# A change to a kernel

A Trainium2 kernel in raw Bass. Each change is traced through the code before it is run; then its result is given, and at the end why.

## The inputs

From the reference program:

~~~python
kernel_name = 'mk_adaln_d2_jaxref_r4_f5a8ec'
~~~

The reference program's inputs, by name, type and shape:

~~~text
L0_attn_x: float32 [1, 2048, 512]
L0_attn_Wq: float32 [512, 512]
L0_attn_bq: float32 [512]
L0_attn_Wk: float32 [512, 64]
L0_attn_bk: float32 [64]
L0_attn_Wv: float32 [512, 64]
L0_attn_bv: float32 [64]
L0_attn_Wo: float32 [512, 512]
L0_attn_bo: float32 [512]
L0_ffn_gate_weight: float32 [64, 512]
L0_ffn_gate_up_proj: float32 [64, 384, 512]
L0_ffn_down_proj: float32 [64, 512, 192]
L0_ffn_similarity: float32 [64, 64]
L0_c: float32 [1, 512]
L0_wmod: float32 [512, 3072]
L1_attn_Wq: float32 [512, 512]
L1_attn_bq: float32 [512]
L1_attn_Wkv: float32 [512, 256]
L1_attn_bkv: float32 [256]
L1_attn_Wo: float32 [512, 512]
L1_attn_bo: float32 [512]
L1_ffn_SU_ug: float32 [512]
L1_ffn_SU_dp: float32 [2048]
L1_ffn_Wscale_ug: float32 [4096]
L1_ffn_Wscale_dp: float32 [512]
L1_ffn_W_up: float32 [2048, 512]
L1_ffn_W_gate: float32 [2048, 512]
L1_ffn_W_down: float32 [512, 2048]
L1_c: float32 [1, 512]
L1_wmod: float32 [512, 3072]
~~~

## The kernel

This version passes the check below. Parts that the changes do not touch are left out, as marked.

~~~python
from contextlib import ExitStack
import concourse.bass as bass
from concourse import mybir
ALU = mybir.AluOpType
ACT = mybir.ActivationFunctionType
AX = mybir.AxisListType
F32 = mybir.dt.float32
BF16 = mybir.dt.bfloat16
I32 = mybir.dt.int32
U32 = mybir.dt.uint32
F16 = mybir.dt.float16
P = 128
S, C = 2048, 512
NT = S // P
KC = C // P
HD = 32
HP = P // HD
EPS = 1e-5
# ... lines 19 to 31 left out
RING = 4
NKV1 = 4
# ... lines 34 to 36 left out
INTER = 2048
FT = INTER // P
GT = 4
GN = GT * P
DVE_M, DVE_W = 12, 9
DVE_F = 21
ARENA = 24120
UPW, DOWNW = KC * 2 * FI, 2 * C
AHEAD = 3
KEPT = RING * (UPW + DOWNW)
# ... lines 47 to 52 stand in the diff
        self.eng, self.sem, self.base, self.k = eng, sem, 0, 0
    def did(self, ins):
        self.k += 1
        ins.then_inc(self.sem, 1)
    def settle(self):
        self.eng.wait_ge(self.sem, self.base + self.k)
    def loop(self, i, per):
        self.first, self.per = self.k, per
        self.base, self.k = i * per + self.first, 0
    def end(self, turns):
        assert self.k == self.per, ("steps a turn", self.k)
        self.base, self.k = 0, self.first + turns * self.per
def wait_tile(eng, sem, per, tile, k=None):
    if isinstance(tile, int) and tile < 0:
        return
    eng.wait_ge(sem, tile * per + (per if k is None else k))
def shift(tile, by):
    return tile + by
# ... lines 71 to 76 left out
def adaln_two_layers(nc, a, out):
    ctx = ExitStack()
    with ctx:
        def sb(name, shape, dt=F32):
            return ctx.enter_context(nc.sbuf_tensor(name, shape, dt))
        def sem(name):
            return ctx.enter_context(nc.semaphore(name))
        def dram(name, shape, dt=F32):
            return nc.dram_tensor(name, shape, dt).ap()
        def phase_semaphores(ph):
            mine = []
            ph.callback(nc.all_engine_barrier)
            ph.callback(nc.clear_and_free_semaphores, mine)
            def psem(name):
                mine.append(nc.alloc_semaphore(name=name))
                return mine[-1]
            return psem
        h_moe = dram("h_moe", [S + P, C + E])
        x_sum = [dram(f"x_sum{b}", [S + P, C]) for b in range(2)]
        x_res = sb("x_res", [P, NT, C])
        mod = sb("mod", [P, 2, 6, C])
        ident = sb("ident", [P, P])
# ... lines 99 to 102 left out
        neg_half = sb("neg_half", [P, 1])
        route = sb("route", [P, 8 * C])
        had = sb("had", [P, P])
        iota_row = sb("iota_row", [P, E])
        iota_col = sb("iota_col", [P, 1])
        slot_iota = sb("slot_iota", [P, SLOTS], F16)
        tok_f = sb("tok_f", [P, NT])
        down_scale = sb("down_scale", [P, C])
# ... lines 111 to 116 stand in the diff
        psum = [ctx.enter_context(nc.psum_tensor(f"bank{i}", [P, 512], F32)) for i in range(8)]
        class Carver:
# ... lines 119 to 131 left out
        NHEAD = C // HD
# ... lines 133 to 141 left out
        class Routed:
            def __init__(self):
# ... lines 144 to 153 left out
                pairs = lambda at: route[:, at:at + NT * E].rearrange("p (i n) -> p i n", n=P)
# ... lines 155 to 179 left out
        with ExitStack() as ph, nc.Block() as block:
            psem = phase_semaphores(ph)
# ... lines 182 to 191 left out
            c_in, consts_in, c_done, c_wide, mod_mm, mod_out, dve_steps, pool_steps = (
                psem(n) for n in
                ("c_in", "consts_in", "c_done", "c_wide", "mod_mm", "mod_out", "setup_dve_steps", "setup_pool_steps"))
            wm_in = [psem(f"wm_in{j}") for j in range(6)]
# ... lines 196 to 247 left out
        with ExitStack() as ph, nc.Block() as block:
            psem = phase_semaphores(ph)
# ... lines 250 to 257 left out
            h, hT = cv(C), cv(KC, P)
# ... lines 259 to 337 left out
                def turn(g, f, s, p, w, z):
                    if s is not None:
                        sp.wait_ge(kv_out, last_block(s) + 1)
                        sp.wait_ge(ready, 1)
                        if s >= 2:
                            sp.wait_ge(o_mm, 4 * (s - 1))
                        for win in range(2):
                            for at, blk, rows in pieces(s, win):
                                for to in (at, W0 + at):
                                    sp.dma_start(vw[to:to + rows.stop - rows.start, s % 2, win, :, 0:HD], vrow[rows, blk]).then_inc(vw_in[s % 2], 16)
                        sp.dma_start(x_sum[1][s * P:(s + 1) * P], zero[:, 0:C]).then_inc(filled, 16)
                        if s == 0:
                            for b in range(2):
                                sp.dma_start(x_sum[b][S:S + P], zero[:, 0:C]).then_inc(filled, 16)
                            sp.dma_start(h_moe[S:S + P], zero).then_inc(filled, 16)
                        if s >= NT - 2 - WMB and s < NT - 2:
                            sp.dma_start(routed.wm[:, s - (NT - 2 - WMB)], wmods[s - (NT - 2 - WMB)]).then_inc(wm_in, 16)
                    if z is not None:
                        sp.wait_ge(h2_done, z + 1)
                        sp.dma_start(h_moe[z * P:(z + 1) * P, 0:C], h2[:, z % 2]).then_inc(h2_stored[z % 2], 16)
                        sp.dma_start(x_sum[0][z * P:(z + 1) * P], x_res[:, z]).then_inc(x_kept, 16)
                    if f == NB - 1:
                        sp.wait_ge(xhat1, NB)
                        sp.dma_start(wd[:], a["ffn_down"]).then_inc(wd_in, 16)
# ... lines 362 to 375 left out
                def turn(g, f, s, p, w, z):
                    if z is not None:
                        b = z % 2
                        pool.wait_ge(xhat2, z + 1)
                        st.did(nc.gpsimd.tensor_tensor(h2[:, b], h2[:, b], mod[:, 0, 4], ALU.mult))
                        st.settle()
                        nc.gpsimd.tensor_tensor(h2[:, b], h2[:, b], mod[:, 0, 3], ALU.add).then_inc(h2_done, 1)
                    if w is not None:
                        pool.wait_ge(ready, 2)
                        pool.wait_ge(x_in, 16)
                        nc.gpsimd.tensor_tensor(x_res[:, w], x_res[:, w], bo, ALU.add).then_inc(x_pre, 1)
                    if g is not None:
                        pool.wait_ge(stats1, g + 1)
                        nc.gpsimd.tensor_tensor(r1[:, 1:2], st1[:, 7:8], neg_half[:], ALU.pow).then_inc(rstd1, 1)
                        pool.wait_ge(xhat1, g + 1)
                        st.did(nc.gpsimd.tensor_tensor(h, h, mod[:, 0, 1], ALU.mult))
                        st.settle()
                        nc.gpsimd.tensor_tensor(h, h, mod[:, 0, 0], ALU.add).then_inc(h_done, 1)
                    if w is not None:
                        pool.wait_ge(x_out, w + 1)
                        nc.gpsimd.tensor_tensor(r2[:, 1:2], st2[:, 7:8], neg_half[:], ALU.pow).then_inc(rstd2, 1)
                schedule(turn)
            @block.scalar
            def _(act):
                def exps(pair):
                    act.wait_ge(lg_shift, pair + 1)
                    two = lg[:, pair % 2]
# ... lines 403 to 540 left out
            def _(dve):
                st = Steps(dve, dve_steps)
                def absorb():
                    st.settle()
                    st.did(nc.vector.memset(spare[0:1], 0.0))
# ... lines 546 to 573 left out
                def shift_pair(pair):
                    two = lg[:, pair % 2]
# ... lines 576 to 579 left out
                def choose(pair):
                    two = lg[:, pair % 2]
# ... lines 582 to 690 left out
        with ExitStack() as ph, nc.Block() as block:
            psem = phase_semaphores(ph)
# ... lines 693 to 716 left out
            below = cv(2 * E)
# ... lines 718 to 971 left out
        with ExitStack() as ph, nc.Block() as block:
            psem = phase_semaphores(ph)
# ... lines 974 to 993 left out
            w_in = [psem(f"m_w_in{r}") for r in range(RING)]
# ... lines 995 to 1000 left out
                def tile(t):
                    return (t, t % 2, t // 2) if t >= 0 else None
# ... lines 1003 to 1053 left out
            def _(pool):
# ... lines 1055 to 1057 left out
                def turn(before, g, after):
                    if after is not None:
                        t, b, _ = after
                        wait_tile(pool, w_read, 1, shift(t, -2))
                        wait_tile(pool, xT_mm, 1, shift(t, -2))
                        pool.sem_inc(slots_known, 1)
                        slots = slot_rows[:, t:t + 1] if isinstance(t, int) and t < 2 else st_tok[:, b]
                        nc.gpsimd.indirect_dma_start(out=xg[:, b], out_offset=None, in_=h_moe,
                                                     in_offset=bass.IndirectOffsetOnAxis(ap=slots, axis=0)).then_inc(x_in[b], 16)
                    if before is not None:
                        t, b, _ = before
                        if not isinstance(t, int) or t >= 2:
                            wait_tile(pool, y_out, 1, shift(t, -2))
                            pool.sem_inc(rows_known, 1)
                            add_rows(b)
                used = schedule(pool, turn)
                pairs = (used + 1) // 2
# ... lines 1075 to 1123 left out
            def _(act):
                def turn(before, g, after):
                    if before is not None:
                        t, b, _ = before
                        wait_tile(act, hT_mm, 1, t)
                        wait_tile(act, y_mm, 1, shift(t, -2), 2)
                        nc.scalar.copy(hiddenT[:, b], psum[4 + b][0:FH, 0:2 * P].rearrange("p (n q) -> p n q", n=2)).then_inc(hT_out, 1)
                    if g is not None:
                        t, b, _ = g
                        wait_tile(act, gu_mm, 1, t)
                        wait_tile(act, hidden_done, 1, shift(t, -2))
                        nc.scalar.activation(gate_act[:, b], psum[2 + b][:, 0:FI], ACT.Silu).then_inc(gate_done, 1)
                    if after is not None:
                        t, b, _ = after
                        wait_tile(act, xT_mm, 1, t)
                        wait_tile(act, gu_mm, 1, shift(t, -2))
                        nc.scalar.copy(xgT[:, b].rearrange("p k n -> p (k n)"), psum[b][:]).then_inc(xT_out, 1)
                schedule(act, turn)
            @block.vector
            def _(dve):
# ... lines 1144 to 1168 left out
                def butterfly(n, src, dst):
                    sv = src.rearrange("p (a two n) c -> p a two n c", two=2, n=n)
                    dv = dst.rearrange("p (a two n) c -> p a two n c", two=2, n=n)
# ... lines 1172 to 1184 left out
                def turn(before, g, after):
                    if after is not None:
                        e = dve.value_load(tile_expert[0:1, bass.ds(after[0], 1)], min_val=0, max_val=E - 1)
                    if g is not None:
                        t, b, _ = g
                        wait_tile(dve, gate_done, 1, t)
                        wait_tile(dve, hT_mm, 1, shift(t, -2))
                        wait_tile(dve, w_read, 1, t)
                        nc.vector.scalar_tensor_tensor(hidden[:, b], gate_act[:, b], row_w[:, b:b + 1], psum[2 + b][:, FI:2 * FI],
                                                       ALU.mult, ALU.mult).then_inc(hidden_done, 1)
                    if after is not None:
                        t, b, half = after
                        wait_tile(dve, x_in[b], 16, half)
                        wait_tile(dve, hidden_done, 1, shift(t, -2))
                        nc.vector.tensor_copy(st_tok[:, b], column(shift(t, 2)))
                        nc.vector.tensor_copy(row_w[:, b:b + 1], xg[:, b, bass.ds(e + C, 1)]).then_inc(w_read, 1)
                    if before is not None:
                        t, b, half = before
                        wait_tile(dve, y_mm, 1, t, 2)
                        wait_tile(dve, y_added[b], 16, shift(half, -1))
                        nc.vector.tensor_copy(st_dst[:, b], column(t))
                        nc.vector.tensor_tensor(y[:, b], psum[6 + b][:], mod[:, 0, 5], ALU.mult).then_inc(y_out, 1)
# ... lines 1207 to 1235 left out
        with ExitStack() as ph, nc.Block() as block:
            psem = phase_semaphores(ph)
# ... lines 1238 to 1256 left out
            assert cv.at <= TAIL, cv.at
            free = mod[:, 0].rearrange("p j c -> p (j c)")
            oT = free[:, 0:C].rearrange("p (r n) -> p r n", r=HP)
            rb = free[:, C:2 * C]
            hT = free[:, 2 * C:3 * C].rearrange("p (k n) -> p k n", k=KC)
# ... lines 1262 to 1267 stand in the diff
                     "kv_rows", "roped_q", "roped", "qT_mm", "q_in", "kx_done", "kT_mm", "k_in", "s_mm", "mx_done", "meta_sub",
                     "exp_done", "meta_exp", "r_done", "rb_out", "pT_mm", "pT_out", "pM_mm", "pM_out", "o_mm", "o_out", "wo_mm", "x_pre", "x_out",
                     "meta_mm", "v_meta_done", "dve_steps", "pool_steps")
            (ready, x_sums, stats, rstd, xhat, h_done, hT_mm, hT_out, q_mm, q_rows, kv_mm,
             kv_rows, roped_q, roped, qT_mm, q_in, kx_done, kT_mm, k_in, s_mm, mx_done, meta_sub,
             exp_done, meta_exp, r_done, rb_out, pT_mm, pT_out, pM_mm, pM_out, o_mm, o_out, wo_mm, x_pre, x_out,
             meta_mm, v_meta_done, dve_steps, pool_steps) = (psem("b_" + n) for n in names)
            x_in = [psem(f"b_x_in{b}") for b in range(XB)]
            rope_in = [psem(f"b_rope_in{b}") for b in range(2)]
# ... lines 1277 to 1284 stand in the diff
                return (0,) if t == 0 else (0, 1)
            def copies_before(t, c):
                return c if t == 0 else NKV1 + 2 * NKV1 * (t - 1) + 2 * c
# ... lines 1288 to 1290 left out
            def _(sp):
                def rows_in(t):
                    if t >= XB:
                        sp.wait_ge(x_sums, t - XB + 1)
                    sp.dma_start(x_res[:, t], x_sum[0][t * P:(t + 1) * P]).then_inc(x_in[t % XB], 16)
                    sp.dma_start(xb[:, t % XB], x_sum[1][t * P:(t + 1) * P]).then_inc(x_in[t % XB], 16)
# ... lines 1297 to 1303 stand in the diff
                        sp.dma_start(rope[:, y % 2], tables[y]).then_inc(rope_in[y % 2], 16)
# ... lines 1305 to 1312 stand in the diff
                mul = lambda out, x, y: nc.gpsimd.tensor_tensor(out, x, y, ALU.mult)
                def rotate(t, rows, at, n):
                    b = t % 2
                    x = qk[:, b, rows]
                    pairs = x.rearrange("p h (i two) -> p h i two", two=2)
# ... lines 1318 to 1323 left out
                    st.did(mul(x, x, rope[:, b, at].unsqueeze(1).to_broadcast([P, n, HD])))
                    st.settle()
                    return nc.gpsimd.tensor_tensor(x, x, rot[:, rows], ALU.add)
# ... lines 1327 to 1333 stand in the diff
                    if y is not None:
                        pool.wait_ge(stats, y + 1)
                        if y:
                            pool.wait_ge(xhat, y)
                        nc.gpsimd.tensor_tensor(r1[:, 1:2], st1[:, 7:8], neg_half[:], ALU.pow).then_inc(rstd, 1)
                    if p is not None:
                        pool.wait_ge(rope_in[p % 2], 16 * (p // 2 + 1))
                        pool.wait_ge(q_rows, p + 1)
# ... lines 1342 to 1347 stand in the diff
                        st.settle()
                        nc.gpsimd.tensor_tensor(h, h, mod[:, 1, 0], ALU.add).then_inc(h_done, 1)
# ... lines 1350 to 1355 stand in the diff
                copy = nc.scalar.copy
                def exps(t, c):
                    if t >= 2 and c == 0:
                        act.wait_ge(r_done, t - 1)
                    for r in range(HP):
                        n = HP * c + r
                        act.wait_ge(mx_done, NHEAD * t + n + 1)
# ... lines 1363 to 1365 left out
                def copy_pT(t, c):
                    if t and c == 0:
                        act.wait_ge(o_mm, 2 * NKV1 * t)
# ... lines 1369 to 1375 stand in the diff
                            act.wait_ge(o_out, w)
                        copy(rb, b_r[:]).then_inc(rb_out, 1)
                    if p is not None:
                        act.wait_ge(hT_mm, p + 1)
                        if p:
                            act.wait_ge(kv_mm, p)
                        copy(hT.rearrange("p k n -> p (k n)"), bb[:]).then_inc(hT_out, 1)
                    if f is not None:
                        act.wait_ge(qT_mm, f + 1)
                        if f >= 2:
                            act.wait_ge(s_mm, NHEAD * (f - 1))
                        copy(qT[:, f % 2].rearrange("p c n -> p (c n)"), ba[:]).then_inc(q_in, 1)
# ... lines 1388 to 1393 stand in the diff
                                copy(rT, bb[0:NHEAD, 2 * P:3 * P]).then_inc(pM_out, 1)
                                copy(metaT.rearrange("p b n -> p (b n)"), bb[:, 0:2 * P]).then_inc(pM_out, 1)
                            if f is not None:
                                act.wait_ge(kT_mm, f + 1)
                                act.wait_ge(ready, 1)
                                if s is not None:
                                    act.wait_ge(s_mm, NHEAD * (s + 1))
# ... lines 1401 to 1404 left out
                                copy(kT[:, :, at:at + P], fresh).then_inc(k_in, 1)
                        if s is not None:
                            exps(s, c)
                    if s is not None:
                        act.wait_ge(meta_sub, NKV1 * (s + 1))
# ... lines 1410 to 1413 left out
            def _(pe):
                def scores(t, c):
# ... lines 1416 to 1418 left out
                    pe.wait_ge(mx_done, NHEAD * t + HP * c)
# ... lines 1420 to 1422 left out
                def turn_probs(t, c):
                    pe.wait_ge(exp_done, NHEAD * t + HP * c + HP)
# ... lines 1425 to 1427 left out
                    for k in chunks(t):
                        for r in range(HP):
# ... lines 1430 to 1436 stand in the diff
                        pe.wait_ge(h_done, p + 1)
                        if p:
# ... lines 1439 to 1443 left out
                        mm.then_inc(hT_mm, 1)
                    if f is not None:
# ... lines 1446 to 1448 left out
                        for c in range(NKV1):
                            mm = nc.tensor.transpose(ba[:, c * P:(c + 1) * P], qk[:, f % 2, HP * c:HP * c + HP].rearrange("p h d -> p (h d)"), ident[:])
                        mm.then_inc(qT_mm, 1)
# ... lines 1452 to 1457 stand in the diff
                        turn_probs(a, 0)
                    if p is not None:
                        pe.wait_ge(hT_out, p + 1)
                        for k in range(KC):
                            mm = nc.tensor.matmul(bb[:], hT[:, k], wq[:, k], start=(k == 0), stop=(k == KC - 1))
# ... lines 1463 to 1467 left out
                    if p is not None:
# ... lines 1469 to 1471 left out
                        mm.then_inc(kv_mm, 1)
# ... lines 1473 to 1486 left out
                    if a is not None:
# ... lines 1488 to 1494 left out
                        nc.tensor.transpose(bb[0:NHEAD, 2 * P:3 * P], rinv, ident[:]).then_inc(pM_mm, 1)
                    if f is not None:
                        pe.wait_ge(kx_done, f + 1)
                        pe.wait_ge(q_in, f + 1)
                        if w is not None:
                            pe.wait_ge(x_out, w + 1)
# ... lines 1501 to 1520 left out
            def _(dve):
                st = Steps(dve, dve_steps)
                def absorb():
                    st.settle()
                    st.did(nc.vector.memset(spare[:, 1:2], 0.0))
# ... lines 1526 to 1533 left out
                def maxima(t, c):
# ... lines 1535 to 1538 left out
                    if t >= 2 and c == 0:
                        dve.wait_ge(exp_done, NHEAD * (t - 1))
                        dve.wait_ge(pM_mm, t - 1)
                    for r in range(HP):
                        n = HP * c + r
                        dve.wait_ge(s_mm, NHEAD * t + n + 1)
                        nc.vector.tensor_tensor_reduce(slot(t, c)[:, r], psum[r][:, 0:KEYS1], mask1[:, kind], -1.0, 3e38, ALU.add, ALU.min,
                                                       accum_out=nmx[:, t % 2, n:n + 1]).then_inc(mx_done, 1)
                    dve.wait_ge(mx_done, NHEAD * t + HP * c + HP)
                    heads = slice(HP * c, HP * c + HP)
                    nc.vector.tensor_tensor(prob_meta[:, t % 2, heads], nmx[:, t % 2, heads].unsqueeze(2).to_broadcast([P, HP, META]),
                                            slot(t, c)[:, :, 0:META], ALU.subtract).then_inc(meta_sub, 1)
                def sums(t):
                    dve.wait_ge(meta_exp, t + 1)
                    dve.wait_ge(exp_done, NHEAD * t + NHEAD)
# ... lines 1554 to 1560 left out
                def join_rows(t):
                    dve.wait_ge(x_in[t % XB], 32 * (t // XB + 1))
                    nc.vector.tensor_tensor(x_res[:, t], x_res[:, t], xb[:, t % XB], ALU.add).then_inc(x_sums, 1)
                def statistics(t):
                    dve.wait_ge(x_sums, t + 1)
                    if t:
                        dve.wait_ge(xhat, t)
                    absorb()
                    st.did(nc.vector.bn_stats(st1[:, 0:6], x_res[:, t]))
                    absorb()
# ... lines 1571 to 1577 stand in the diff
                            dve.wait_ge(wo_mm, w)
                        dve.wait_ge(rb_out, w + 1)
                        nc.vector.tensor_tensor(oT.rearrange("p r n -> p (r n)"), b_o[:], rb, ALU.mult).then_inc(o_out, 1)
# ... lines 1581 to 1584 left out
                    if f is not None:
# ... lines 1586 to 1588 left out
                        nc.vector.tensor_copy(kx[:], qk[:, f % 2, NHEAD:].unsqueeze(2).to_broadcast([P, NKV1, HP, HD])).then_inc(kx_done, 1)
# ... lines 1590 to 1592 left out
                    if p is not None:
                        dve.wait_ge(q_mm, p + 1)
                        if p >= 2:
# ... lines 1596 to 1601 stand in the diff
                        maxima(s, 1)
                    if y is not None:
                        dve.wait_ge(rstd, y + 1)
                        dve.wait_ge(stats, y + 1)
# ... lines 1606 to 1611 stand in the diff
                            dve.wait_ge(o_mm, 2 * NKV1 * (p - VRING + 2))
                        st.did(nc.vector.tensor_tensor(qk[:, p % 2, NHEAD:].rearrange("p h d -> p (h d)"), bb[:, 0:NKV1 * HD], bqk_row[:, C:], ALU.add))
                        st.settle()
                        nc.vector.tensor_tensor(v[:, p % VRING].rearrange("p h d -> p (h d)"), bb[:, NKV1 * HD:2 * NKV1 * HD], bv_row, ALU.add).then_inc(kv_rows, 1)
                    if s is not None:
                        maxima(s, 2)
                    if w is not None:
# ... lines 1619 to 1624 stand in the diff
                dve.wait_ge(x_out, NT)
        with ExitStack() as ph, nc.Block() as block:
            psem = phase_semaphores(ph)
            NG = NT // GT
            FR = mybir.dt.float32r
# ... lines 1630 to 1658 stand in the diff
                with eng.Fori(1, NG - 1) as g:
                    if steps:
                        steps.loop(g - 1, per)
                    group(g, False)
                if steps:
                    steps.end(NG - 2)
                group(NG - 1, True)
                finish()
            def tile_at(f):
# ... lines 1668 to 1680 stand in the diff
                        if last and f >= FT - RING:
                            break
                        nxt = (f + RING) % FT
                        sp.wait_ge(w_lo_done, g * FT + f + 1)
                        sp.dma_start(raw[:, nxt % RING], a["ffn_up"][nxt]).then_inc(w_in[nxt % RING], 16)
                schedule(sp, lambda: None, group, lambda: None)
            @block.gpsimd
            def _(pool):
                st = Steps(pool, pool_steps)
                def norm(t, b):
                    wait_tile(pool, stats, 1, t)
                    nc.gpsimd.tensor_tensor(r1[:, b:b + 1], st1[:, 7:8], neg_half[:], ALU.pow).then_inc(rstd, 1)
                    wait_tile(pool, xhat, 1, t)
                    st.did(nc.gpsimd.tensor_tensor(h[:, b], h[:, b], mod[:, 1, 4], ALU.mult))
                    st.settle()
# ... lines 1696 to 1706 stand in the diff
                    passes = [(x, y) for (x_h, x_l), (y_h, y_l) in pairs for x, y in ((x_h, y_h), (x_h, y_l), (x_l, y_h))]
                    for n, (x, y) in enumerate(passes):
                        mm = nc.tensor.matmul(bank, x, y, start=(n == 0), stop=(n == len(passes) - 1))
# ... lines 1710 to 1728 stand in the diff
                    n, b = g * FT + f, f % 2
                    wait_tile(pe, in_lo_done, 1, n)
                    if f == 0:
                        wait_tile(pe, y_out, GT, shift(g, -1))
# ... lines 1733 to 1740 left out
                def group(g, last):
                    wait_tile(pe, x_lo_done, KC, g)
                    for f in range(FT):
                        n, b = g * FT + f, f % 2
                        wait_tile(pe, w_lo_done, 1, n)
                        wait_tile(pe, gate_done, 1, shift(n, -1))
                        pair = lambda k, half: ((w_hi[:, b, k, half], w_lo[:, b, k, half]), (x_hi[:, k], x_lo[:, k]))
                        product(gate_bank[:], [pair(k, 0) for k in range(KC)]).then_inc(gate_mm, 1)
                        wait_tile(pe, inner_done, 1, shift(n, -1))
# ... lines 1750 to 1763 left out
                schedule(pe, prepare, group, lambda: down(NG - 1, FT - 1))
            @block.scalar
# ... lines 1766 to 1783 stand in the diff
                    dst = out_rows[t] if isinstance(t, int) else out_rows[bass.ds(t, 1)].rearrange("o p c -> (o p) c")
# ... lines 1785 to 1792 stand in the diff
                def group(g, last):
                    for f in range(FT):
                        n, b = g * FT + f, f % 2
                        if f < FT - 1:
# ... lines 1797 to 1800 left out
                        wait_tile(act, inner_done, 1, shift(n, -2))
                        nc.scalar.activation(gate_act[:, b], gate_bank[:], ACT.Silu, scale=scales[:, 0, f:f + 1]).then_inc(gate_done, 1)
                        if first(g):
                            nc.scalar.copy(wd_hi[:, f], wd[:, f]).then_inc(wd_hi_done, 1)
                        wait_tile(act, inner_done, 1, n)
                        wait_tile(act, down_mm, 1, shift(n, -2))
                        nc.scalar.copy(in_hi[:, b], inner).then_inc(in_hi_done, 1)
# ... lines 1808 to 1823 left out
            def _(dve):
                st = Steps(dve, dve_steps)
                sub = lambda out, x, y: nc.vector.tensor_tensor(out, x, y, ALU.subtract)
                def absorb():
# ... lines 1828 to 1834 stand in the diff
                    st.did(nc.vector.bn_aggr(st1[:, 6:8], st1[:, 0:6]))
# ... lines 1836 to 1848 stand in the diff
                        st.did(nc.vector.tensor_tensor(dv[:, x, 0], sv[:, x, 0], sv[:, x, 1], ALU.add))
                        st.did(nc.vector.tensor_tensor(dv[:, x, 1], sv[:, x, 0], sv[:, x, 1], ALU.subtract))
                    st.settle()
                    sv, dv = pairs(mixT, 2), pairs(hT, 2)
                    st.did(nc.vector.tensor_tensor(dv[:, 0, 0], sv[:, 0, 0], sv[:, 0, 1], ALU.add))
                    st.settle()
# ... lines 1855 to 1865 stand in the diff
                        wait_tile(dve, down_mm, FT, g)
# ... lines 1867 to 1882 stand in the diff
                    for f in range(FT):
                        n, b = g * FT + f, f % 2
                        if f < FT - 1:
# ... lines 1886 to 1893 left out
                        wait_tile(dve, in_lo_done, 1, shift(n, -1))
                        nc.vector.scalar_tensor_tensor(inner, up_bank[:], scales[:, 1, f:f + 1], gate_act[:, b],
                                                       ALU.mult, ALU.mult).then_inc(inner_done, 1)
                        if first(g):
                            wait_tile(dve, wd_hi_done, 1, f)
                            sub(wd_lo[:, f], wd[:, f], wd_hi[:, f].bitcast(F32)).then_inc(wd_lo_done, 1)
                        wait_tile(dve, in_hi_done, 1, n)
                        sub(in_lo[:, b], inner, in_hi[:, b].bitcast(F32)).then_inc(in_lo_done, 1)
# ... lines 1902 to 1916 left out
def constants():
    import numpy as np
    r = np.arange(P)
    had = np.ones((1, 1), np.float32)
    while had.shape[0] < P:
        had = np.block([[had, had], [had, -had]]).astype(np.float32)
    squares = np.stack([np.eye(P), (r[:, None] < r[None, :]), had]).astype(np.float32)
    at = HOP * (r[:, None] // W0)
# ... lines 1925 to 1969 left out
~~~

## The check

Each version is built for the chip and then run in the instruction-level simulator with its race detector on. The run must end, and the outputs must be finite and agree with the reference within bounds. A version can fail by a data race, a semaphore race, a deadlock, NaN or inf, wrong values, a read of memory that it has not written, or a refusal by the build. The simulator fills memory that was never written with NaN and refuses most reads of bytes that still belong to an earlier tile.

## Change 1, to the kernel above

~~~diff
--- before.py
+++ after.py
@@ -47,6 +47,8 @@
 SCRATCH0 = KEPT + NT * E + E + 2 * C
 TAIL = 16820
 TEND = TAIL + NT * E + 2 * E + 2
+RAW = KC * 2 * P
+EARLY = 3
 WMB = 3
 class Steps:
     def __init__(self, eng, sem):
@@ -111,6 +113,7 @@
         slot_rows = sb("slot_rows", [P, SLOTS + 4], I32)
         tile_expert = sb("tile_expert", [1, SLOTS + 2], I32)
         expert_end = sb("expert_end", [1, E], I32)
+        ffn_scales = sb("ffn_scales", [P, 3, FT])
         scoped = ctx.enter_context(ExitStack())
         wd = scoped.enter_context(nc.sbuf_tensor("wd", [P, FT, C], F32))
         arena = scoped.enter_context(nc.sbuf_tensor("arena", [P, ARENA], F32))
@@ -1262,6 +1265,13 @@
             rot = free[:, 3 * C:3 * C + NQK * HD].rearrange("p (h d) -> p h d", h=NQK)
             prob_meta = free[:, 5 * C:6 * C].rearrange("p (b h k) -> p b h k", b=2, h=NHEAD)
             h = down_scale[:]
+            assert EARLY * RAW <= KC * C + KC * 2 * NKV1 * HD
+            hz = route[:, KC * GN:].rearrange("p (i c) -> p i c", i=GT)
+            hzT = route[:, 0:KC * GN].rearrange("p (k n) -> p k n", k=KC)
+            z_st, z_r = cv(GT, 8), cv(GT)
+            assert cv.at <= TAIL, cv.at
+            (z_stats, z_rstd, z_xhat, z_done, zT_mm, zT_out, z_in) = (
+                psem("b_" + n) for n in ("z_stats", "z_rstd", "z_xhat", "z_done", "zT_mm", "zT_out", "z_in"))
             XB, ROWS_AHEAD = 8, 4
             xb = route[:].rearrange("p (b c) -> p b c", b=XB)
             names = ("ready", "x_sums", "stats", "rstd", "xhat", "h_done", "hT_mm", "hT_out", "q_mm", "q_rows", "kv_mm",
@@ -1277,8 +1287,9 @@
             ba, bb, b_o, b_r = psum[6], psum[7], psum[4], psum[5]
             def schedule(turn):
                 tile = lambda t: t if 0 <= t < NT else None
+                first_rows = {NT - 3: (0, 1), NT - 2: (2, 3)}
                 for m in range(-3, NT + 2):
-                    turn(y=tile(m + 3), p=tile(m + 2), f=tile(m + 1), s=tile(m), a=tile(m - 1), w=tile(m - 2))
+                    turn(y=tile(m + 3), p=tile(m + 2), f=tile(m + 1), s=tile(m), a=tile(m - 1), w=tile(m - 2), z=first_rows.get(m, ()))
             def slot(t, c):
                 return prob[:, (HP * t + c) % GROUPS]
             def chunks(t):
@@ -1297,7 +1308,7 @@
                 for t in range(ROWS_AHEAD):
                     rows_in(t)
                 tables = a["rope"].rearrange("(t p) k d -> t p k d", p=P)
-                def turn(y, p, f, s, a, w):
+                def turn(y, p, f, s, a, w, z):
                     if y is not None:
                         if y >= 2:
                             sp.wait_ge(roped, y - 1)
@@ -1305,8 +1316,15 @@
                         if y + ROWS_AHEAD < NT:
                             rows_in(y + ROWS_AHEAD)
                 schedule(turn)
+                sp.dma_start(ffn_scales[:, 0:2], a["ug_cols"]).then_inc(z_in, 16)
+                sp.dma_start(ffn_scales[:, 2], a["su_dp_cols"]).then_inc(z_in, 16)
+                sp.wait_ge(kv_mm, NT)
+                for r in range(EARLY):
+                    at = TAIL + r * RAW
+                    sp.dma_start(arena[:, at:at + RAW].rearrange("p (k h n) -> p k h n", k=KC, h=2), a["ffn_up"][r]).then_inc(z_in, 16)
                 for b in range(2):
                     sp.wait_ge(rope_in[b], 16 * NT // 2)
+                sp.wait_ge(z_in, 16 * (2 + EARLY))
             @block.gpsimd
             def _(pool):
                 st = Steps(pool, pool_steps)
@@ -1327,7 +1345,7 @@
                 st.did(nc.gpsimd.memset(kT[:], 0.0))
                 st.settle()
                 pool.sem_inc(ready, 1)
-                def turn(y, p, f, s, a, w):
+                def turn(y, p, f, s, a, w, z):
                     if w is not None:
                         pool.wait_ge(xhat, w + 1)
                         nc.gpsimd.tensor_tensor(x_res[:, w], x_res[:, w], bo, ALU.add).then_inc(x_pre, 1)
@@ -1342,6 +1360,9 @@
                         if p:
                             pool.wait_ge(roped, p)
                         rotate(p, slice(0, NHEAD), 0, NHEAD).then_inc(roped_q, 1)
+                    for i in z:
+                        pool.wait_ge(z_stats, i + 1)
+                        nc.gpsimd.tensor_tensor(z_r[:, i:i + 1], z_st[:, i, 7:8], neg_half[:], ALU.pow).then_inc(z_rstd, 1)
                     if y is not None:
                         pool.wait_ge(xhat, y + 1)
                         st.did(mul(h, h, mod[:, 1, 1]))
@@ -1350,6 +1371,11 @@
                     if p is not None:
                         pool.wait_ge(kv_rows, p + 1)
                         rotate(p, slice(NHEAD, NQK), 2, NKV1).then_inc(roped, 1)
+                    for i in z:
+                        pool.wait_ge(z_xhat, i + 1)
+                        st.did(mul(hz[:, i], hz[:, i], mod[:, 1, 4]))
+                        st.settle()
+                        nc.gpsimd.tensor_tensor(hz[:, i], hz[:, i], mod[:, 1, 3], ALU.add).then_inc(z_done, 1)
                 schedule(turn)
             @block.scalar
             def _(act):
@@ -1369,7 +1395,7 @@
                     for n, k in enumerate(chunks(t)):
                         act.wait_ge(pT_mm, copies_before(t, c) + n + 1)
                         copy(probT[:, k, c].rearrange("p r n -> p (r n)"), psum[4 + k][:]).then_inc(pT_out, 1)
-                def turn(y, p, f, s, a, w):
+                def turn(y, p, f, s, a, w, z):
                     if w is not None:
                         act.wait_ge(o_mm, 2 * NKV1 * w + HP)
                         if w:
@@ -1388,6 +1414,9 @@
                     for c in range(NKV1):
                         if a is not None:
                             copy_pT(a, c)
+                        if a == NT - 1:
+                            act.wait_ge(zT_mm, c + 1)
+                            copy(hzT[:, :, c * P:(c + 1) * P], psum[c][:].rearrange("p (k n) -> p k n", k=KC)).then_inc(zT_out, 1)
                         if c == NKV1 - 1:
                             if a is not None:
                                 act.wait_ge(pM_mm, a + 1)
@@ -1430,7 +1459,7 @@
                             at = META + P * k
                             mm = nc.tensor.transpose(psum[4 + k][:, r * P:(r + 1) * P], slot(t, c)[:, r, at:at + P], ident[:])
                         mm.then_inc(pT_mm, 1)
-                def turn(y, p, f, s, a, w):
+                def turn(y, p, f, s, a, w, z):
                     if s is not None:
                         scores(s, 0)
                     if p is not None:
@@ -1452,6 +1481,13 @@
                     if f == 0:
                         pe.wait_ge(kv_rows, 1)
                         nc.tensor.matmul(b_r[:, 0:NKV1 * HD], spread, v[0:META, 0].rearrange("p h d -> p (h d)"), start=True, stop=True).then_inc(meta_mm, 1)
+                    if a == NT - 1:
+                        pe.wait_ge(mx_done, NHEAD * NT)
+                        for i in range(GT):
+                            pe.wait_ge(z_done, i + 1)
+                            for k in range(KC):
+                                mm = nc.tensor.transpose(psum[i][:, k * P:(k + 1) * P], hz[:, i, k * P:(k + 1) * P], ident[:])
+                            mm.then_inc(zT_mm, 1)
                     if a is not None:
                         if a == 0:
                             pe.wait_ge(v_meta_done, 1)
@@ -1571,7 +1607,33 @@
                     st.did(nc.vector.bn_aggr(st1[:, 6:8], st1[:, 0:6]))
                     st.settle()
                     nc.vector.tensor_scalar(st1[:, 7:8], st1[:, 7:8], EPS, None, ALU.add).then_inc(stats, 1)
-                def turn(y, p, f, s, a, w):
+                def z_statistics(i):
+                    dve.wait_ge(x_out, i + 1)
+                    absorb()
+                    st.did(nc.vector.bn_stats(z_st[:, i, 0:6], x_res[:, i]))
+                    absorb()
+                    st.did(nc.vector.bn_aggr(z_st[:, i, 6:8], z_st[:, i, 0:6]))
+                    st.settle()
+                    nc.vector.tensor_scalar(z_st[:, i, 7:8], z_st[:, i, 7:8], EPS, None, ALU.add).then_inc(z_stats, 1)
+                def z_rows(i):
+                    dve.wait_ge(z_rstd, i + 1)
+                    dve.wait_ge(z_stats, i + 1)
+                    dve.wait_ge(x_sums, NT)
+                    nc.vector.tensor_scalar(hz[:, i], x_res[:, i], z_st[:, i, 6:7], z_r[:, i:i + 1], ALU.subtract, ALU.mult).then_inc(z_xhat, 1)
+                def mix():
+                    dve.wait_ge(zT_out, GT)
+                    hzM = hz.rearrange("p i c -> p (i c)").rearrange("p (k n) -> p k n", k=KC)
+                    pairs = lambda x, n: x.rearrange("p (x two n) c -> p x two n c", two=2, n=n)
+                    sv, dv = pairs(hzT, 1), pairs(hzM, 1)
+                    for x in range(KC // 2):
+                        st.did(nc.vector.tensor_tensor(dv[:, x, 0], sv[:, x, 0], sv[:, x, 1], ALU.add))
+                        st.did(nc.vector.tensor_tensor(dv[:, x, 1], sv[:, x, 0], sv[:, x, 1], ALU.subtract))
+                    st.settle()
+                    sv, dv = pairs(hzM, 2), pairs(hzT, 2)
+                    st.did(nc.vector.tensor_tensor(dv[:, 0, 0], sv[:, 0, 0], sv[:, 0, 1], ALU.add))
+                    st.did(nc.vector.tensor_tensor(dv[:, 0, 1], sv[:, 0, 0], sv[:, 0, 1], ALU.subtract))
+                    st.settle()
+                def turn(y, p, f, s, a, w, z):
                     if w is not None:
                         dve.wait_ge(o_mm, 2 * NKV1 * (w + 1))
                         if w:
@@ -1596,6 +1658,8 @@
                             dve.wait_ge(qT_mm, p - 1)
                             dve.wait_ge(kx_done, p - 1)
                         nc.vector.tensor_tensor(qk[:, p % 2, 0:NHEAD].rearrange("p h d -> p (h d)"), bb[:], bqk_row[:, 0:C], ALU.add).then_inc(q_rows, 1)
+                    for i in z:
+                        z_statistics(i)
                     if a is not None:
                         sums(a)
                     if s is not None:
@@ -1606,6 +1670,8 @@
                         if y:
                             dve.wait_ge(hT_mm, y)
                         nc.vector.tensor_scalar(h, x_res[:, y], st1[:, 6:7], r1[:, 1:2], ALU.subtract, ALU.mult).then_inc(xhat, 1)
+                    for i in z:
+                        z_rows(i)
                     if p is not None:
                         dve.wait_ge(kv_mm, p + 1)
                         if p >= VRING - 1:
@@ -1619,6 +1685,8 @@
                         dve.wait_ge(wo_mm, w + 1)
                         dve.wait_ge(x_pre, w + 1)
                         nc.vector.tensor_tensor(x_res[:, w], ba[:], x_res[:, w], ALU.add).then_inc(x_out, 1)
+                    if a == NT - 1:
+                        mix()
                     if s is not None:
                         maxima(s, 3)
                 schedule(turn)
@@ -1630,29 +1698,36 @@
             scoped.close()
             def fr(name, *shape):
                 return ph.enter_context(nc.sbuf_tensor(name, [P, *shape], FR))[:]
+            print([x for x in dir(wd) if not x.startswith('__')])
             wd_lo, wd_hi = fr("wd_lo", FT, C), fr("wd_hi", FT, C)
             w_hi, w_lo = fr("w_hi", 2, KC, 2, P), fr("w_lo", 2, KC, 2, P)
-            x_hi, x_lo = fr("x_hi", KC, GN), fr("x_lo", KC, GN)
             in_hi, in_lo = fr("in_hi", 2, GN), fr("in_lo", 2, GN)
-            arena = ph.enter_context(nc.sbuf_tensor("ffn_arena", [P, RING * KC * 2 * P + GN + 64], F32))
+            x_hi = fr("x_hi", KC, GN)
+            below = FT * C + 2 * RAW * 2 + 2 * GN * 2 + KC * GN
+            ph.enter_context(nc.sbuf_tensor("ffn_gap", [P, TAIL - below], F32))
+            raw_early = [arena[:, at:at + RAW].rearrange("p (k h n) -> p k h n", k=KC, h=2) for at in range(TAIL, TAIL + EARLY * RAW, RAW)]
+            arena = ph.enter_context(nc.sbuf_tensor("ffn_arena", [P, RING * RAW + GN + 64], F32))
+            x_lo = fr("x_lo", KC, GN)
+            print('ADDR', wd.name if hasattr(wd,'name') else wd)
             cv = Carver()
             raw = cv(RING, KC, 2, P)
             inner = cv(GN)
-            scales, su_dp = cv(2, FT), cv(FT)
+            scales, su_dp = ffn_scales[:, 0:2], ffn_scales[:, 2]
             st1, r1 = cv(8), cv(2)
             spare = cv(1)
             old_mod, old_hot = mod[:, 0], route[:]
             h, y, gate_act = old_mod[:, 0:2], old_mod[:, 2:4], old_mod[:, 4:6]
             hT, mixT = (old_hot[:, n * KC * GN:(n + 1) * KC * GN].rearrange("p (k n) -> p k n", k=KC) for n in range(2))
-            names = ("scale_in", "stats", "rstd", "xhat", "h_done", "hT_mm", "hT_out", "mixed", "xT_mm", "x_hi_done",
+            names = ("stats", "rstd", "xhat", "h_done", "hT_mm", "hT_out", "mixed", "xT_mm", "x_hi_done",
                      "x_lo_done", "w_hi_done", "w_lo_done", "gate_mm", "up_mm", "gate_done", "inner_done", "in_hi_done",
                      "in_lo_done", "wd_hi_done", "wd_lo_done", "down_mm", "y_out", "scaled", "dve_steps", "pool_steps")
-            (scale_in, stats, rstd, xhat, h_done, hT_mm, hT_out, mixed, xT_mm, x_hi_done,
+            (stats, rstd, xhat, h_done, hT_mm, hT_out, mixed, xT_mm, x_hi_done,
              x_lo_done, w_hi_done, w_lo_done, gate_mm, up_mm, gate_done, inner_done, in_hi_done,
              in_lo_done, wd_hi_done, wd_lo_done, down_mm, y_out, scaled, dve_steps, pool_steps) = (psem("f_" + n) for n in names)
             w_in = [psem(f"f_w_in{r}") for r in range(RING)]
             y_stored = [psem(f"f_y_stored{b}") for b in range(2)]
             gate_bank, up_bank = psum[4], psum[5]
+            x_bank = lambda g, k: psum[k] if first(g) else psum[6 + k % 2]
             def schedule(eng, prepare, group, finish, steps=None, per=0):
                 prepare()
                 group(0, False)
@@ -1668,13 +1743,15 @@
                 return (f - 1) // 3 if f % 3 == 1 and 0 < f < 3 * GT else None
             def first(g):
                 return isinstance(g, int) and g == 0
+            def raw_of(g, f):
+                return raw_early[f] if first(g) and f < EARLY else raw[:, f % RING]
             def landed(eng, g, f):
-                eng.wait_ge(w_in[f % RING], g * (16 * FT // RING) + 16 * (f // RING + 1))
+                early = 1 if f % RING < EARLY else 0
+                if not first(g) or f // RING + 1 > early:
+                    eng.wait_ge(w_in[f % RING], g * (16 * FT // RING) + 16 * (f // RING + 1 - early))
             @block.sync
             def _(sp):
-                sp.dma_start(scales[:], a["ug_cols"]).then_inc(scale_in, 16)
-                sp.dma_start(su_dp, a["su_dp_cols"]).then_inc(scale_in, 16)
-                for r in range(RING):
+                for r in range(EARLY, RING):
                     sp.dma_start(raw[:, r], a["ffn_up"][r]).then_inc(w_in[r], 16)
                 def group(g, last):
                     for f in range(FT):
@@ -1696,11 +1773,11 @@
                     nc.gpsimd.tensor_tensor(h[:, b], h[:, b], mod[:, 1, 3], ALU.add).then_inc(h_done, 1)
                 norm(0, 0)
                 norm(1, 1)
-                with pool.Fori(0, NT // 2 - 1) as i:
+                with pool.Fori(0, (NT - GT) // 2 - 1) as i:
                     st.loop(i, 2)
                     norm(i * 2 + 2, 0)
                     norm(i * 2 + 3, 1)
-                st.end(NT // 2 - 1)
+                st.end((NT - GT) // 2 - 1)
             @block.tensor
             def _(pe):
                 def product(bank, pairs):
@@ -1710,19 +1787,17 @@
                     return mm
                 def transposes(t, i):
                     b = i % 2
-                    wait_tile(pe, h_done, 1, t)
-                    wait_tile(pe, hT_out, 1, shift(t, -2))
+                    wait_tile(pe, h_done, 1, shift(t, -GT))
+                    wait_tile(pe, hT_out, 1, shift(t, -GT - 2))
                     for k in range(KC):
                         mm = nc.tensor.transpose(psum[6 + b][:, k * P:(k + 1) * P], h[:, b, k * P:(k + 1) * P], ident[:])
                     mm.then_inc(hT_mm, 1)
                 def transform(g, k):
-                    wait_tile(pe, mixed, 1, g)
-                    if k >= 2:
+                    wait_tile(pe, mixed, 1, shift(g, -1))
+                    if k >= 2 and not first(g):
                         wait_tile(pe, x_lo_done, KC, g, k - 1)
-                    nc.tensor.matmul(psum[6 + k % 2][:], had[:], hT[:, k], start=True, stop=True).then_inc(xT_mm, 1)
+                    nc.tensor.matmul(x_bank(g, k)[:], had[:], hT[:, k], start=True, stop=True).then_inc(xT_mm, 1)
                 def prepare():
-                    for i in range(GT):
-                        transposes(i, i)
                     for k in range(KC):
                         transform(0, k)
                 def down(g, f):
@@ -1766,18 +1841,18 @@
             def _(act):
                 out_rows = out[0].rearrange("(t p) c -> t p c", p=P)
                 def copy_hT(t, i):
-                    wait_tile(act, hT_mm, 1, t)
+                    wait_tile(act, hT_mm, 1, shift(t, -GT))
                     if i == 0:
                         wait_tile(act, xT_mm, 1, shift(t, -1))
                     nc.scalar.copy(hT[:, :, i * P:(i + 1) * P], psum[6 + i % 2][:].rearrange("p (k n) -> p k n", k=KC)).then_inc(hT_out, 1)
                 def split_x(g, k):
                     wait_tile(act, xT_mm, KC, g, k + 1)
-                    nc.scalar.copy(x_hi[:, k], psum[6 + k % 2][:]).then_inc(x_hi_done, 1)
+                    nc.scalar.copy(x_hi[:, k], x_bank(g, k)[:]).then_inc(x_hi_done, 1)
                 def split_w(g, f):
                     n = g * FT + f
                     landed(act, g, f)
                     wait_tile(act, up_mm, 1, shift(n, -2))
-                    nc.scalar.copy(w_hi[:, f % 2], raw[:, f % RING]).then_inc(w_hi_done, 1)
+                    nc.scalar.copy(w_hi[:, f % 2], raw_of(g, f)).then_inc(w_hi_done, 1)
                 def store(g, i):
                     t = g * GT + i
                     wait_tile(act, y_out, 1, t)
@@ -1785,8 +1860,6 @@
                     act.dma_start(dst, y[:, i % 2]).then_inc(y_stored[i % 2], 16)
                 def prepare():
                     split_w(0, 0)
-                    for i in range(GT):
-                        copy_hT(i, i)
                     for k in range(KC):
                         split_x(0, k)
                     act.wait_ge(scaled, 1)
@@ -1828,7 +1901,7 @@
                     st.settle()
                     st.did(nc.vector.memset(spare[:], 0.0))
                 def stats_of(t):
-                    wait_tile(dve, xhat, 1, shift(t, -1))
+                    wait_tile(dve, xhat, 1, shift(t, -GT - 1))
                     absorb()
                     st.did(nc.vector.bn_stats(st1[:, 0:6], tile_of(x_res, t)))
                     absorb()
@@ -1836,13 +1909,13 @@
                     st.settle()
                     nc.vector.tensor_scalar(st1[:, 7:8], st1[:, 7:8], EPS, None, ALU.add).then_inc(stats, 1)
                 def xhat_of(t, b):
-                    wait_tile(dve, rstd, 1, t)
-                    wait_tile(dve, stats, 1, t)
-                    wait_tile(dve, hT_mm, 1, shift(t, -2))
+                    wait_tile(dve, rstd, 1, shift(t, -GT))
+                    wait_tile(dve, stats, 1, shift(t, -GT))
+                    wait_tile(dve, hT_mm, 1, shift(t, -GT - 2))
                     nc.vector.tensor_scalar(h[:, b], tile_of(x_res, t), st1[:, 6:7], r1[:, b:b + 1],
                                             ALU.subtract, ALU.mult).then_inc(xhat, 1)
                 def mix(g):
-                    wait_tile(dve, hT_out, GT, g)
+                    wait_tile(dve, hT_out, GT, shift(g, -1))
                     pairs = lambda x, n: x.rearrange("p (x two n) c -> p x two n c", two=2, n=n)
                     sv, dv = pairs(hT, 1), pairs(mixT, 1)
                     for x in range(KC // 2):
@@ -1855,11 +1928,11 @@
                     nc.vector.tensor_tensor(dv[:, 0, 1], sv[:, 0, 0], sv[:, 0, 1], ALU.subtract).then_inc(mixed, 1)
                 def rest_x(g, k):
                     wait_tile(dve, x_hi_done, KC, g, k + 1)
-                    sub(x_lo[:, k], psum[6 + k % 2][:], x_hi[:, k].bitcast(F32)).then_inc(x_lo_done, 1)
+                    sub(x_lo[:, k], x_bank(g, k)[:], x_hi[:, k].bitcast(F32)).then_inc(x_lo_done, 1)
                 def rest_w(g, f):
                     n, b = g * FT + f, f % 2
                     wait_tile(dve, w_hi_done, 1, n)
-                    sub(w_lo[:, b], raw[:, f % RING], w_hi[:, b].bitcast(F32)).then_inc(w_lo_done, 1)
+                    sub(w_lo[:, b], raw_of(g, f), w_hi[:, b].bitcast(F32)).then_inc(w_lo_done, 1)
                 def outputs(g):
                     for i in range(GT):
                         t = g * GT + i
@@ -1867,16 +1940,11 @@
                         wait_tile(dve, y_stored[i % 2], 16, shift(g * (GT // 2) + i // 2, -1))
                         nc.vector.tensor_tensor(y[:, i % 2], psum[i][:], tile_of(x_res, t), ALU.add).then_inc(y_out, 1)
                 def prepare():
-                    dve.wait_ge(scale_in, 32)
                     st.did(nc.vector.tensor_scalar(scales[:], scales[:], float(C) ** -0.5, None, ALU.mult))
                     st.settle()
                     nc.vector.tensor_tensor(scales[:, 1], scales[:, 1], su_dp, ALU.mult).then_inc(scaled, 1)
                     dve.wait_ge(scaled, 1)
                     rest_w(0, 0)
-                    for t in range(GT):
-                        stats_of(t)
-                        xhat_of(t, t % 2)
-                    mix(0)
                     for k in range(KC):
                         rest_x(0, k)
                 def group(g, last):
~~~

### Trace

1. Hunks in order.
   - Constants: RAW = 4·2·128 = 1024, EARLY = 3. A new tensor `ffn_scales` [P,3,16] is allocated outside `scoped`.
   - Attention phase: views `hz` = route[2048:4096] and `hzT` = route[0:2048], carved `z_st`/`z_r`, and seven z semaphores. `schedule` passes `z`.
   - SP: two scale DMAs plus three `ffn_up` DMAs into arena[TAIL...], all on `z_in`.
   - Pool: z pow, multiply, add. ACT: four copies psum[0..3] to `hzT`. PE: 16 transposes into psum[0..3]. DVE: `z_statistics`, `z_rows`, `mix`.
   - FFN phase: prints, new tensor order, `ffn_gap`, `raw_early`, `x_bank`, a shifted `landed`, `scale_in` removed, group 0 preparation removed, and counts shifted by GT.

2. `ffn_scales` adds 192 bytes a partition. The printed large tensors sum to 32768+24576+512+16384+512+2048+32768+96480 = 206048 bytes. The usable space is near 212992. SLOTS and lines 99 to 102 are left out, so the total cannot be formed; growth is small.

3. Does `xb` still hold live rows under `hz`? `xb` slots 4..7 are tiles 12..15, and `z_rows` waits `x_sums, NT`. `hzT` covers slots 0..3, and its writer, ACT, waits `zT_mm`, which follows `z_done`, which follows `z_rows`. Both are covered by the `x_sums` wait.

4. Schedule trips: m = 13 gives z=(0,1), w=11, p=15; m = 14 gives z=(2,3), w=12, p=None. `z_statistics` waits `x_out, i+1`, long met.
   Pool at m=13 does q rotation, two pows, k rotation, then `z_xhat`. DVE does `q_rows`, statistics, maxima, `z_rows` (needs both pows), then `kv_rows`. Pool needs `kv_rows` only after the pows. Could that be a circle? Both pows are issued before Pool waits `kv_rows`, so none forms.

5. Same-engine dependencies on DVE: bn_stats, absorb, bn_aggr and settle precede the EPS add. `z_rows` waits `z_stats` and `z_rstd` before reading the pointer scalars. On Pool, `st.settle()` separates the multiply from the add on `hz`. PE waits `z_done, i+1`, and increments come in order.

6. PE at m=16 (a=15) waits `mx_done, 256`, so every reduction out of psum[0..3] has finished, and no scores follow since s is None. Pool finished z work in turn 14, which needs nothing from PE turn 16.
   ACT copies bank c after `zT_mm, c+1`; PE then writes another bank. `hzT[:, :, c*P:(c+1)*P]` is [P,4,128], equal to the source view.

7. Can DVE `mix` block its own feeders? It waits `zT_out, 4`, with the last copy at ACT c=3 after `copy_pT(15,3)`. DVE has already issued `sums(15)` and the `x_out` add for w=14. Lines 1473 to 1494 of PE are left out; the printed x_out wait sits under f not None, and f is None here. No printed line closes a circle.
   `mix` then writes `hz` (transposes finished, by `zT_out`), settles, writes `hzT`, and settles. Two butterfly stages match the FFN `mix`, whose result also lands in route[0:2048].

8. SP preload: range TAIL..TAIL+3072. The assert bounds it by KC·C + KC·2·NKV1·HD = 2048+1024, the size of the q and kv weights. `sp.wait_ge(kv_mm, NT)` comes first, and matmuls complete in program order, so q reads are done too. The carving lines that place those weights are left out. `z_in` is awaited only at 16·5 = 80, the full total, so sharing it cannot expose a partial landing. The new `cv.at <= TAIL` assert has 36 more floats under it; its inputs are left out.

9. FFN layout, relative to the old arena's start: `wd_lo` covers the old wd (8192 floats). Then wd_hi 8192, w_hi+w_lo 4096, in_hi+in_lo 2048, x_hi 2048 give 16384 = `below`. The gap is 436, so the new arena begins at 16820 = TAIL and raw slots 0..2 coincide with `raw_early`. Arena 4672 gives 21492, x_lo 2048 gives 23540, under 24120.
   Does placement hold exactly? 436 floats is 1744 bytes, 54.5 times 32. Were the allocator to round to 32 bytes, raw[0] would reach 16 bytes into raw_early[1], and the DMA for f=4, gated only by `w_lo_done` 1, would race with `split_w(0,1)`. No printed line states a rounding for `nc.sbuf_tensor`, so this stays a risk. The author's prints touch only Python attributes and emit no instruction.

10. Is raw data written before its read? f=0,1,2 of group 0 use `raw_early`, complete before the phase barrier. f=3: the wait is 16 on w_in[3], met by SP's sole initial load. f=4: 16·(2-1)=16 on w_in[0], the first DMA there. g=1, f=0: 64, after tiles 4,8,12,16. Last g=3, f=12: 192+48=240, the fifteenth load on w_in[0]. Each refill follows `w_lo_done`, so one is in flight per semaphore.

11. `scale_in` removal: the DMAs are covered by `z_in` 80 before the barrier. DVE scales and settles before the product.

12. x banks: group 0 transforms go to psum[0..3], one each, so dropping the k≥2 wait reuses nothing. `rest_x` follows `x_hi_done`, so ACT and DVE never read one bank together. `down` writes psum[0..3] only after the group's `wait_tile(pe, x_lo_done, KC, g)`. Banks 6 and 7 are then first used by the transposes of tiles 4 and 5.

13. Shifted counts. Tile 4: `h_done`≥1, `stats`≥1, `rstd`≥1; its reuse waits are negative integers and skip. Tile 6: `hT_out`≥1 and `hT_mm`≥1. Tile 15: `h_done`≥12. Pool makes 2 + 2·5 = 12 norms with `stats` 1..12. `mix(1)` waits `hT_out` 4; `transform(1,·)` waits `mixed` 1; `mix(3)` waits 12. `copy_hT(4,0)` waits `xT_mm` 4, so ready `hT` is not overwritten early. Counts agree.

14. Weighing: no printed fault is certain. The riskiest access is the refill of raw[0] beside `raw_early[1]`, closed by the sum `below` plus gap = TAIL if allocation is exact. Next are the left-out carving behind the asserts and the SBUF total. The forecast is a pass, with a data race as the chief alternative.

Verdict before the run: it passes the check (chance of passing: 66 in 100).

### Result

The version failed with a data race.

~~~text
RaceCondition: Single-core race (core 0)
READ(arena) without proper synchronization with prior op WRITE(ffn_arena) that updates f_w_in0 to 16, but this READ only waited on f_w_in0 >= 0 since its last clear or decrement (34 increments before that are not counted). The prior op is SDMA packets on HWDGE queue of SP (qSPDynamicHW) engines 0,1,2,3,4,5,6,7,8,9,10,11,12,13,14,15 (#357 on engine 0).
Prior Instruction I-11904 :  SP DMACopy wait:S[f_w_lo_done]>=1 out=[dt.float32@ffn_arena_set:[[4672, 128], [1, 1024]]] in=[dt.float32@in_ffn_up_set+524288:[[1024, 128], [1, 1024]]] queue=qSPDynamicHW mode=Copy oob_is_err=True cce_op=AluOpType.bypass single_packet=False ant_dge_precooked=True  update:S[f_w_in0]+=16
Current Instruction I-14166 : ACT TensorCopy wait:S[f_scaled]>=1 out=[dt.float32r@w_hi_set+1024:[[2048, 128], [1, 1024]]] in=[dt.float32@arena_set+17844:[[24120, 128], [1, 1024]]]  update:S[f_w_hi_done]++1
~~~

## Trying a fix

Step 9 named this: `ffn_gap` is 436 floats, so rounding moves `ffn_arena` past TAIL. The f=4 refill (I-11904, `f_w_lo_done` 1) then reaches arena+17844, `raw_early[1]`, read by I-14166. A repair needs a rounded gap while raw still starts at TAIL.

~~~diff
--- before.py
+++ after.py
@@ -1705,5 +1705,6 @@
             x_hi = fr("x_hi", KC, GN)
             below = FT * C + 2 * RAW * 2 + 2 * GN * 2 + KC * GN
-            ph.enter_context(nc.sbuf_tensor("ffn_gap", [P, TAIL - below], F32))
+            lead = (TAIL - below) % 32
+            ph.enter_context(nc.sbuf_tensor("ffn_gap", [P, TAIL - below - lead], F32))
             raw_early = [arena[:, at:at + RAW].rearrange("p (k h n) -> p k h n", k=KC, h=2) for at in range(TAIL, TAIL + EARLY * RAW, RAW)]
             arena = ph.enter_context(nc.sbuf_tensor("ffn_arena", [P, RING * RAW + GN + 64], F32))
@@ -1711,4 +1712,5 @@
             print('ADDR', wd.name if hasattr(wd,'name') else wd)
             cv = Carver()
+            cv(lead)
             raw = cv(RING, KC, 2, P)
             inner = cv(GN)
~~~

The gap becomes 416 floats, 1664 bytes, a multiple of 32, 64 and 128. Twenty carved floats put raw[0] back at 16820, ending exactly at 17844, and raw[3] at 19892, beyond `raw_early[2]`. The carved total is 4639 of 4672. The left-out Carver and allocator, or a later race hidden so far, are the remaining risks; a pass is likelier. Chance of passing: 83 in 100.

The patched version passed the check.

The pass fits a ring in which each refill touches only a kept tile that its wait has released: raw[0] now lies exactly on `raw_early[0]`. The version was not run on a chip. That `cv(lead)` moves `raw` by exactly 20 floats rests on the `Carver` lines, which are left out. The try's "A repair needs a rounded gap" is too strict: a refill wait that also counts the neighbouring tile would order the shared bytes as well (not run). It does not show the rounding unit, since a gap of 1664 bytes is a multiple of 32, 64 and 128. The patch cures the fault by placement and adds no wait. It gives up no overlap, only 20 floats of the arena's slack. No assert yet ties `raw` to `TAIL`, and one could be added.

## Why change 1 failed

The rule is that the wait before a refill must cover the last read of every kept tile whose bytes the slot touches. `w_lo_done` counts tiles by number, so it releases one tile and not its neighbour. The rounding itself is inferred from the message and the passing run; no printed line states it.

Before the change no tile was kept across the phases: all four slots were loaded inside the FFN phase through `raw`, and `landed` waited on `w_in` for every tile.

A chip with these addresses could be harmed (not run): the DMA may replace a few floats a partition of tile 1 before they are read, because nothing here orders SP's refill after ACT's read.

The trace in hindsight. Step 9 built the right failure and then shelved it: "No printed line states a rounding for `nc.sbuf_tensor`, so this stays a risk." Its earlier sentence, that the new arena begins at 16820 and that raw slots 0..2 coincide with `raw_early`, is false: it assumed byte-exact placement, which no printed line states either. Its later ends, 21492 and 23540, rest on the same assumption. Step 14 repeated this with "if allocation is exact".

The printed code gave warning. The other tensors counted in `below`, and `ARENA` at 96480 bytes, are all multiples of 32 bytes. Among the tensors placed from the start of `wd_lo` up to `ffn_arena`, the new `TAIL - below` is the one size that is not, and no assert ties the address of `ffn_arena` to `arena` at `TAIL`. The overlap of two allocations therefore rested on an unchecked rule, and that made it the leading fault.

Step 10 closed `f=0,1,2` as "complete before the phase barrier". That settles who wrote the bytes, not who overwrites them before the read. Step 9 also missed the sibling: under the same rounding, the refill of `raw[:, 1]` with tile 5, gated by `w_lo_done` 2, reaches 16 bytes into `raw_early[2]` (not run). The patched version removes that overlap too, since it moves the whole ring.

To carry over. When a later allocation must land on bytes kept from an earlier one through a filler tensor, work out its address with the allocator's rounding, or assert the address. Sizes that are multiples of the rounding unit add no padding; the unit is not shown here, and 32 bytes is only the one that step 9 considered. If the address is off, recompute which kept tile each refill touches and what its wait actually releases.
